# A change to a kernel

A Trainium2 kernel in raw Bass. Each change is traced through the code before it is run; then its result is given, and at the end why.

## The inputs

From the reference program:

~~~python
kernel_name = 'mk_seq_postln_d1_jaxref_r4_40f791'
~~~

The reference program's inputs, by name, type and shape:

~~~text
L0_attn_hidden_states: float32 [16, 512, 256]
L0_attn_Wq: float32 [256, 256]
L0_attn_bq: float32 [256]
L0_attn_Wk: float32 [256, 256]
L0_attn_bk: float32 [256]
L0_attn_Wv: float32 [256, 256]
L0_attn_bv: float32 [256]
L0_attn_Wo: float32 [256, 256]
L0_attn_bo: float32 [256]
L0_ffn_w_gate: float32 [704, 256]
L0_ffn_w_up: float32 [704, 256]
L0_ffn_w_down: float32 [256, 704]
~~~

## The kernel

This version passes the check below. Parts that the changes do not touch are left out, as marked.

~~~python
from contextlib import ExitStack
import concourse.bass as bass
from concourse import mybir
F32 = mybir.dt.float32
F32R = mybir.dt.float32r
BF16 = mybir.dt.bfloat16
U16 = mybir.dt.uint16
U32 = mybir.dt.uint32
I32 = mybir.dt.int32
ALU = mybir.AluOpType
ACT = mybir.ActivationFunctionType
AX_X = mybir.AxisListType.X
P = 128
T = 4
HD = 16
BLK = 16
FEPS = 1e-6
LN_EPS = 1e-5
TINY = 1e-12
SHY = 1.0 + 2.0 ** -22
NEWTON = 3
LN_OPS = 4 + 3 * NEWTON
def need(eng, sem, count):
    if not (isinstance(count, int) and count <= 0):
        eng.wait_ge(sem, count)
def layer_kernel(nc, x_tok, x_feat, Wq, bq, Wk, bk, Wv, bv, Wo, bo, w_ffn, I, out):
    D, TOK = x_feat.shape
    NT = TOK // P
    NS = NT // T
    KC = D // P
    HB = P // HD
    NH = D // HD
    NW = w_ffn.shape[0]
    IC = NW // 3
    IP = IC * P
    DC = IC // KC
    HALF = I // 2
    NB = I // BLK
    XB = D // BLK
    with ExitStack() as ctx:
        def sb(name, shape, dt=F32):
            return ctx.enter_context(nc.sbuf_tensor(name, shape, dt))
        def sem(name):
            return ctx.enter_context(nc.semaphore(name))
# ... lines 45 to 55 left out
        qkv_hi = sb("qkv_hi", [P, KC, 3 * D], F32R)
        qkv_lo = sb("qkv_lo", [P, KC, 3 * D], F32R)
        bias_r = sb("bias_r", [P, 3 * D], F32R)
# ... lines 59 to 63 left out
        SCRATCH = 15552
# ... lines 65 to 68 left out
        def cube_r(a, b):
            at = taken_r[0]
            taken_r[0] = at + a * b
            return rounded[:, at:at + a * b].rearrange("p (a b) -> p a b", a=a)
        def part(words, dt=F32):
            at = taken[0]
            taken[0] = at + words
            assert taken[0] <= SCRATCH
            view = scratch[:, at:at + words]
            return view if dt == F32 else view.bitcast(dt)
        def cube(a, b):
            return part(a * b).rearrange("p (a b) -> p a b", a=a)
        w_qkv = part(KC * 3 * D).rearrange("p (c n) -> p c n", c=KC)
        xt_raw = [cube(KC, P) for _ in range(T)]
        bias_f = scratch[:, taken[0]:taken[0] + 3 * D]
        prob = [part(2 * D) for _ in range(2)]
# ... lines 85 to 99 left out
        w_raw = part(D)
        w_xn = part(D)
        w_bf, w_mg, w_c, w_g = (part(D // 2, BF16) for _ in range(4))
# ... lines 103 to 125 left out
        hg = [part(I // 2, BF16) for _ in range(2)]
        assert taken[0] <= until_x_bo
        bank = [ctx.enter_context(nc.psum_tensor(f"bank{k}", [P, 512], F32)) for k in range(6)]
        wide = ctx.enter_context(nc.psum_tensor("wide", [P, 1024], F32))
        pqk, pv = bank[0:2], bank[2]
        pqt, pkv = bank[3:5], bank[5]
        pc, po = wide[:, 0:512], wide[:, 512:1024]
        pg, pu = [bank[0], bank[2]], [bank[1], bank[3]]
        pxt, pd = bank[4], bank[5]
        ld_qkv, ld_bias, ld_wo, st_out = sem("ld_qkv"), sem("ld_bias"), sem("ld_wo"), [sem(f"st_out{k}") for k in range(T)]
        ld_w = sem("ld_w")
        ld_xt = [sem(f"ld_xt{k}") for k in range(T)]
        ld_x = [sem(f"ld_x{k}") for k in range(T)]
        consts = sem("consts")
        wq_hi_s, wq_lo_s, bias_s = sem("wq_hi_s"), sem("wq_lo_s"), sem("bias_s")
        w_max, w_s2s, w_invs, w_scs, w_xns, w_bfs, w_ands, w_mgs, w_cs, w_gs, w_qs, w_t, w_his, w_los = (
            sem(f"w_{k}") for k in "max s2 inv sc xn bf and mg c g q t hi lo".split())
        a_xhi, a_xlo, a_xbo, a_qk, a_qkv, a_max, a_sub, a_exp, a_v, a_sum, a_eps, a_rec, a_feat = (
            sem(f"a_{k}") for k in "xhi xlo xbo qk qkv max sub exp v sum eps rec feat".split())
        a_post, a_qhi, a_qlo, a_kvm, a_c, a_chi, a_clo, a_out, a_res, a_sm, a_nm, a_sq, a_ln, a_x1 = (
            sem(f"a_{k}") for k in "post qhi qlo kvm c chi clo out res sm nm sq ln x1".split())
        e_max, e_s2s, e_invs, e_scs, e_xns, e_bfs, e_ands, e_mgs, e_cs, e_gs, x_q = (
            sem(f"e_{k}") for k in "max s2 inv sc xn bf and mg c g q".split())
        x_t, x_hi, x_lo = sem("x_t"), sem("x_hi"), sem("x_lo")
        gu_a, gu_b, si_a, si_b, h_a, h_b, h_max, h_s2, h_inv, h_sc, h_xn, h_bf, h_and, h_mg, h_c, h_g, h_q = (
            sem(f"b_{k}") for k in
            "gua gub sia sib ha hb hmax hs2 hinv hsc hxn hbf hand hmg hc hg hq".split())
        h_t, h_hi, h_lo, d_s, y_s, y_sm, y_nm, y_sq, y_ln, y_o = (
            sem(f"b_{k}") for k in "ht hhi hlo d y ysm ynm ysq yln yo".split())
        block = ctx.enter_context(nc.Block())
        A_FROM, A_LOOP, A_TO = -1, (4, NS - 1), NS + 4
        B_FROM, B_LOOP, B_TO = -2, (4, NS - 2), NS + 3
        JOIN = NS + 1
        def live(i, t, ahead=0):
            return not isinstance(i, int) or 0 <= T * i + t + ahead < NT
        def live_seq(i, ahead=0, count=NS):
            return not isinstance(i, int) or 0 <= i + ahead < count
        def pair(i, t, ahead):
            return 2 * i + (t + ahead) // 2, (t + ahead) // 2 % 2
        def run(eng, attention, ffn):
            for i in range(A_FROM, A_LOOP[0]):
                attention(i)
            with eng.Fori(*A_LOOP) as i:
                attention(i)
            for i in range(A_LOOP[1], A_TO):
                for t in range(T):
                    attention(i, [t])
                    if i - JOIN >= B_FROM:
                        ffn(i - JOIN, [t])
            for i in range(A_TO - JOIN, B_LOOP[0]):
                ffn(i)
            with eng.Fori(*B_LOOP) as i:
                ffn(i)
            for i in range(B_LOOP[1], B_TO):
                ffn(i)
        def w_bank(i):
            return pkv if isinstance(i, int) and i > NS else pc
        def rows(m):
            return bass.ds(m * D, D)
        def heads(ap):
            return ap.rearrange("p (h d) -> p h d", d=HD)
        def blocks(ap):
            return ap.rearrange("p (b e) -> p b e", e=BLK)
        def over(ap, n, e=BLK):
            return ap.unsqueeze(2).broadcast_to((P, n, e))
        @block.sync
        def _(sp):
            for k, w in enumerate((Wq, Wk, Wv)):
                sp.dma_start(w_qkv[:, :, k * D:(k + 1) * D],
                             w.rearrange("(c p) n -> p c n", p=P)).then_inc(ld_qkv, 16)
            def loads(i):
                for t in range(T):
                    m = T * i + t
                    if live(i, t):
                        need(sp, a_xhi, m - T + 1)
                        need(sp, a_xlo, m - T + 1)
                        sp.dma_start(xt_raw[t],
                                     x_feat.rearrange("(c p) n -> p c n", p=P)[:, :, bass.ds(m * P, P)]
                                     ).then_inc(ld_xt[t], 16)
                    if live(i, t, -6):
                        s = (t - 6) % T
                        need(sp, a_xbo, m - 6 - T + 1)
                        sp.dma_start(x_in[s], x_tok[bass.ds((m - 6) * P, P), :]).then_inc(ld_x[s], 16)
            loads(0)
            sp.dma_start(wo[:, :, :], Wo.rearrange("(c p) n -> p c n", p=P)).then_inc(ld_wo, 16)
            sp.dma_start(bo_b[:, :], bo.rearrange("(a n) -> a n", a=1).broadcast_to((P, D))).then_inc(ld_wo, 16)
            for i in range(1, A_LOOP[0]):
                loads(i)
            with sp.Fori(*A_LOOP) as i:
                loads(i)
            for i in range(A_LOOP[1], NS + 2):
                loads(i)
            def stores(i):
                for t in range(T):
                    m = T * i + t
                    sp.wait_ge(y_o, m + 1)
                    sp.dma_start(out[bass.ds(m * P, P), :], o_t[t]).then_inc(st_out[t], 16)
            with sp.Fori(0, NS) as i:
                stores(i)
            for t in range(T):
                sp.wait_ge(st_out[t], 16 * NS)
        @block.gpsimd
        def _(pool):
            pool.memset(bias_r[:, :].bitcast(F32), 0.0)
            pool.memset(ones_r[:, :].bitcast(F32), 0.0)
            pool.memset(mask[:, :, :], 1.0)
            pool.memset(ident[:, :], 0.0).then_inc(consts, 1)
            pool.wait_ge(consts, 1)
            pool.memset(ones_r[0:1, :].bitcast(F32), 1.0)
            pool.memset(ones_r[32:33, :].bitcast(F32), 1.0).then_inc(consts, 1)
            pool.wait_ge(consts, 2)
            pool.affine_select(out=ident[:, :], in_=ident[:, :], compare_op=ALU.not_equal, fill=1.0,
                               base=0, pattern=[[-1, P]], channel_multiplier=1).then_inc(consts, 1)
            band = mask[:, :, :].rearrange("p c (h d) -> p c h d", d=HD)
            pool.affine_select(out=band, in_=band, compare_op=ALU.is_ge, fill=0.0, base=0,
                               pattern=[[0, KC], [-HD, HB], [0, HD]], channel_multiplier=1).then_inc(consts, 1)
            pool.wait_ge(consts, 4)
            pool.affine_select(out=band, in_=band, compare_op=ALU.is_ge, fill=0.0, base=HD - 1,
                               pattern=[[0, KC], [HD, HB], [0, HD]], channel_multiplier=-1).then_inc(consts, 1)
            pool.memset(hq[0][:, I:IP], 0.0)
            pool.memset(hq[1][:, I:IP], 0.0).then_inc(consts, 1)
            def attention(i, steps=range(T)):
                for t in steps:
                    m = T * i + t
                    if live(i, t, -2):
                        b = t % 2
                        need(pool, a_rec, m - 1)
                        need(pool, a_post, m - 3)
                        pool.tensor_tensor(heads(feat[b]), heads(prob[b]), over(hrec[b], 2 * NH, HD),
                                           ALU.mult).then_inc(a_feat, 1)
                    if live(i, t, 2):
                        s = (t + 2) % T
                        need(pool, a_xhi, m + 3)
                        need(pool, a_qkv, m + 2 - T + 1)
                        pool.tensor_tensor(xt_lo[s], xt_raw[s], xt_hi[s].bitcast(F32),
                                           ALU.subtract).then_inc(a_xlo, 1)
                    if live(i, t, -6):
                        s = (t - 6) % T
                        if isinstance(i, int) and i < A_LOOP[0]:
                            pool.wait_ge(ld_wo, 32)
                        need(pool, ld_x[s], 16 * (i - 1 if t >= 2 else i - 2) + 16)
                        need(pool, a_res, m - 6 - T + 1)
                        pool.tensor_tensor(x_bo[s], x_in[s], bo_b[:, :], ALU.add).then_inc(a_xbo, 1)
                    if t == 2 and live_seq(i, 0, NW):
                        need(pool, w_mgs, i + 1)
                        need(pool, w_gs, i)
                        pool.tensor_tensor(w_c, w_xn, w_mg, ALU.add).then_inc(w_cs, 1)
                    if t == 0 and live_seq(i, 0, NW):
                        need(pool, w_invs, i + 1)
                        need(pool, w_cs, i)
                        need(pool, w_bfs, i)
                        pool.tensor_tensor(blocks(w_xn), blocks(w_raw), over(w_inv, XB), ALU.mult).then_inc(w_xns, 1)
                    if t == 3 and live_seq(i, 0, NW):
                        need(pool, w_t, i)
                        need(pool, w_scs, i + 1)
                        need(pool, w_gs, i + 1)
                        pool.tensor_tensor(blocks(w_q), blocks(w_g), over(w_sc, XB), ALU.mult).then_inc(w_qs, 1)
            def ffn(i, steps=range(T)):
                for t in steps:
                    m = T * i + t
# ... lines 286 to 305 left out
                    if live(i, t, -1):
# ... lines 307 to 309 left out
                        need(pool, h_inv, m)
                        pool.tensor_tensor(blocks(hxn[b1]), blocks(hid[b1]), over(binv[b1], NB),
                                           ALU.mult).then_inc(h_xn, 1)
                        pool.tensor_scalar(bsc[b1], bmx[b1], 1.0 / 6.0, TINY, ALU.mult, ALU.max).then_inc(h_sc, 1)
                    if live(i, t, -2):
                        need(pool, h_sc, m - 1)
# ... lines 316 to 320 left out
                        p, e = pair(i, t, 5)
                        need(pool, e_invs, p + 1)
                        need(pool, e_cs, p - 1)
                        need(pool, e_bfs, p - 1)
                        pool.tensor_tensor(blocks(e_xn[e]), blocks(res[:, bass.ds(p * 2 * D, 2 * D)]),
                                           over(e_inv[e], 2 * XB), ALU.mult).then_inc(e_xns, 1)
            run(pool, attention, ffn)
        @block.scalar
        def _(act):
            for k, b in enumerate((bq, bk, bv)):
                for row in (0, 32):
                    act.dma_start(bias_f[row:row + 1, k * D:(k + 1) * D],
                                  b.rearrange("(a n) -> a n", a=1)).then_inc(ld_bias, 16)
            act.dma_start(w_raw, w_ffn[0, :, :]).then_inc(ld_w, 16)
            act.wait_ge(ld_qkv, 48)
            act.activation(qkv_hi[:, :, :], w_qkv, ACT.Copy).then_inc(wq_hi_s, 1)
            def row_sums(n, norm, ready, sm):
                at = bass.ds(n + norm * NT, 1)
                need(act, sm, n)
                if norm == 1 and isinstance(n, int) and n == 0:
                    act.wait_ge(a_sm, NT)
                need(act, ready, n + 1)
                act.activation(dump[:, 0, :], res[:, rows(n)], ACT.Copy, accum_out=row_sum[:, at]).then_inc(sm, 1)
            def minus_mean(n, norm, sm, nm):
                at = bass.ds(n + norm * NT, 1)
                need(act, sm, n + 1)
                act.activation(row_nm[:, at], row_sum[:, at], ACT.Copy, scale=-1.0 / D).then_inc(nm, 1)
            def squares(n, norm, nm, sq):
                at = bass.ds(n + norm * NT, 1)
                need(act, sq, n)
                if norm == 1 and isinstance(n, int) and n == 0:
                    act.wait_ge(a_sq, NT)
                need(act, nm, n + 1)
                act.activation(dump[:, 1, :], res[:, rows(n)], ACT.Square, bias=row_nm[:, at],
                               accum_out=row_sq[:, at]).then_inc(sq, 1)
            def normalise(n, dst, ln, count, done):
                need(act, ln, count)
                act.activation(dst, res[:, rows(n)], ACT.Identity, bias=nbias[:, bass.ds(n, 1)],
                               scale=rstd[:, bass.ds(n, 1)]).then_inc(done, 1)
            def attention(i, steps=range(T)):
                for t in steps:
                    m = T * i + t
                    b1 = (t - 1) % 2
                    def q_hi():
                        s = (t - 3) % T
                        need(act, a_post, m - 2)
                        need(act, a_out, m - 3 - T + 1)
                        act.activation(qt_hi[s], pqt[b1][:, 0:KC * P].rearrange("p (c n) -> p c n", c=KC),
                                       ACT.Copy).then_inc(a_qhi, 1)
                    if t < 3 and live(i, t, -3):
                        q_hi()
                    if live(i, t, -1):
                        need(act, a_sub, m)
                        act.activation(prob[b1], prob[b1], ACT.Exp).then_inc(a_exp, 1)
                    if live(i, t, -1):
                        need(act, a_qkv, m)
                        need(act, a_post, m - 2)
                        act.activation(v_sb[b1], pv[:, 0:D], ACT.Copy).then_inc(a_v, 1)
                    if t == 1 and live_seq(i, 0, NW):
                        need(act, w_mgs, i)
                        need(act, w_xns, i + 1)
                        act.activation(w_bf, w_xn, ACT.Copy).then_inc(w_bfs, 1)
                    if t == 1 and live_seq(i, 0, NW) and live_seq(i, 1, NW):
                        need(act, w_max, i + 1)
                        need(act, w_xns, i + 1)
                        act.dma_start(w_raw, w_ffn.rearrange("j p n -> (j p) n")[bass.ds((i + 1) * P, P), :]
                                      ).then_inc(ld_w, 16)
                    if t == 3 and live(i, t, -3):
                        q_hi()
                    if live(i, t, 2):
                        s = (t + 2) % T
                        need(act, ld_xt[s], 16 * (i + 1 if t >= 2 else i) + 16)
                        need(act, a_qkv, m + 2 - T + 1)
                        act.activation(xt_hi[s], xt_raw[s], ACT.Copy).then_inc(a_xhi, 1)
                    if t == 2 and live_seq(i, -1):
                        need(act, a_c, i)
                        need(act, a_out, T * (i - 1))
                        act.activation(c_hi[:, :, :], pc.rearrange("p (c n) -> p c n", c=KC),
                                       ACT.Copy).then_inc(a_chi, 1)
                    if t == 0 and live_seq(i, -1, NW):
                        need(act, w_t, i)
                        act.activation(wf_hi[:, :, bass.ds((i - 1) * P, P)],
                                       w_bank(i)[:, 0:D].rearrange("p (c n) -> p c n", c=KC), ACT.Copy).then_inc(w_his, 1)
                    if live(i, t, -8):
                        squares(m - 8, 0, a_nm, a_sq)
                    if live(i, t, -7):
                        row_sums(m - 7, 0, a_res, a_sm)
                    if live(i, t, -14):
                        normalise(m - 14, res[:, rows(m - 14)], a_ln, LN_OPS * (i - 2 if t >= 2 else i - 3), a_x1)
                    if live(i, t, -7):
                        minus_mean(m - 7, 0, a_sm, a_nm)
            def ffn(i, steps=range(T)):
                for t in steps:
                    m = T * i + t
                    b, b1 = t % 2, (t + 1) % 2
                    if isinstance(i, int) and (i, t) == (-1, 3):
                        act.wait_ge(a_qkv, NT)
                        act.wait_ge(a_xlo, NT)
                    if isinstance(i, int) and (i, t) == (0, 0):
# ... lines 420 to 429 left out
                    if t % 2 == 0 and live(i, t, 4):
                        p, e = pair(i, t, 4)
                        need(act, e_xns, p + 1)
                        need(act, e_mgs, p - 1)
                        act.activation(e_bf[e], e_xn[e], ACT.Copy).then_inc(e_bfs, 1)
                    if live(i, t, -6):
                        squares(m - 6, 1, y_nm, y_sq)
# ... lines 437 to 443 left out
                    if live(i, t, -3):
                        need(act, h_t, m - 2)
                        need(act, d_s, m - 4)
                        act.activation(hqt_hi[b1][:, :, :], wide[:, 0:IP].rearrange("p (c n) -> p c n", c=IC),
                                       ACT.Copy).then_inc(h_hi, 1)
                    if live(i, t, 1):
                        need(act, x_t, m + 2)
                        need(act, gu_b, m)
                        act.activation(xqt_hi[b1][:, :, :], pxt[:, 0:KC * P].rearrange("p (c n) -> p c n", c=KC),
                                       ACT.Copy).then_inc(x_hi, 1)
                    if live(i, t, -5):
                        row_sums(m - 5, 1, y_s, y_sm)
                    if live(i, t, -1):
                        need(act, h_xn, m)
                        need(act, h_mg, m - 2)
                        act.activation(hbf[b1], hxn[b1], ACT.Copy).then_inc(h_bf, 1)
                    if live(i, t, -5):
                        minus_mean(m - 5, 1, y_sm, y_nm)
            run(act, attention, ffn)
        @block.vector
        def _(dve):
            dve.wait_ge(consts, 5)
            dve.wait_ge(wq_hi_s, 1)
            dve.tensor_tensor(qkv_lo[:, :, :], w_qkv, qkv_hi[:, :, :].bitcast(F32), ALU.subtract).then_inc(wq_lo_s, 1)
            dve.wait_ge(ld_bias, 96)
            dve.wait_ge(consts, 1)
            dve.tensor_copy(bias_r[0:1, :], bias_f[0:1, :]).then_inc(bias_s, 1)
            dve.tensor_copy(bias_r[32:33, :], bias_f[32:33, :]).then_inc(bias_s, 1)
            dve.wait_ge(bias_s, 2)
            dve.tensor_tensor(bias_r[32:33, :], bias_f[32:33, :], bias_r[32:33, :].bitcast(F32),
                              ALU.subtract).then_inc(bias_s, 1)
            def layer_norm(k, seq, norm, done, sq):
                at = bass.ds(seq * T, T)
                stat = bass.ds(seq * T + norm * NT, T)
                y = rstd[:, at]
                if k == 0:
                    need(dve, done, seq * LN_OPS)
                    if norm == 1 and isinstance(seq, int) and seq == 0:
                        dve.wait_ge(a_ln, NS * LN_OPS)
                        dve.wait_ge(a_x1, T)
                    need(dve, sq, T * (seq + 1))
                    op = dve.tensor_scalar(ln_v[:, :], row_sq[:, stat], 1.0 / D, LN_EPS, ALU.mult, ALU.add)
                else:
                    dve.wait_ge(done, seq * LN_OPS + k)
                    if k == 1:
                        op = dve.tensor_scalar(ln_h[:, :], ln_v[:, :].bitcast(U32), 1, None,
                                               ALU.logical_shift_right)
                    elif k == 2:
                        op = dve.tensor_scalar(y.bitcast(I32), ln_h[:, :], -1.0, float(0x5F3759DF),
                                               ALU.mult, ALU.add)
                    elif k == LN_OPS - 1:
                        op = dve.tensor_tensor(nbias[:, at], row_nm[:, stat], y, ALU.mult)
                    elif k % 3 == 0:
                        op = dve.scalar_tensor_tensor(ln_t[:, :], y, -0.5, y, ALU.mult, ALU.mult)
                    elif k % 3 == 1:
                        op = dve.tensor_tensor(ln_u[:, :], ln_t[:, :], ln_v[:, :], ALU.mult)
                    else:
                        op = dve.scalar_tensor_tensor(y, ln_u[:, :], 1.5, y, ALU.add, ALU.mult)
                op.then_inc(done, 1)
            def attention(i, steps=range(T)):
                for t in steps:
                    m = T * i + t
                    b, b1 = t % 2, (t - 1) % 2
                    def ln(k):
                        if t < 2 and live_seq(i, -3):
                            k += 7 * t
                            if k < LN_OPS:
                                layer_norm(k, i - 3, 0, a_ln, a_sq)
                    def q_lo():
                        s = (t - 3) % T
                        need(dve, a_qhi, m - 2)
                        need(dve, a_out, m - 3 - T + 1)
                        dve.tensor_tensor(qt_lo[s], pqt[b1][:, 0:KC * P].rearrange("p (c n) -> p c n", c=KC),
                                          qt_hi[s].bitcast(F32), ALU.subtract).then_inc(a_qlo, 1)
                    if t == 1 and live_seq(i, 0, NW):
                        need(dve, w_bfs, i + 1)
                        dve.tensor_scalar(w_bf.bitcast(U16), w_bf.bitcast(U16), 0x7F80, None,
                                          ALU.bitwise_and).then_inc(w_ands, 1)
                    def residual():
                        need(dve, a_xbo, m - 6)
                        need(dve, a_out, m - 6)
                        dve.tensor_tensor(res[:, rows(m - 7)], po[:, 0:D], x_bo[(t - 7) % T],
                                          ALU.add).then_inc(a_res, 1)
                    if t < 3 and live(i, t, -3):
                        q_lo()
                    if t < 3 and live(i, t, -7):
                        residual()
                    ln(0)
                    if t == 3 and live_seq(i, 1, NW):
                        need(dve, ld_w, 16 * (i + 2))
                        need(dve, w_scs, i + 1)
                        need(dve, w_s2s, i + 1)
                        dve.tensor_reduce(w_mx, blocks(w_raw), axis=AX_X, op=ALU.max,
                                          apply_absolute_value=True).then_inc(w_max, 1)
                    if t == 3 and live_seq(i, 0, NW):
                        need(dve, w_cs, i + 1)
                        need(dve, w_qs, i)
                        dve.tensor_tensor(w_g, w_c, w_mg, ALU.subtract).then_inc(w_gs, 1)
                    if live(i, t):
                        need(dve, a_qk, m + 1)
                        need(dve, a_sub, m - 1)
                        dve.tensor_reduce(hmax[b], heads(pqk[b][:, :]), axis=AX_X, op=ALU.max).then_inc(a_max, 1)
                    if t == 3 and live(i, t, -3):
                        q_lo()
                    if t == 3 and live(i, t, -7):
                        residual()
                    ln(1)
                    if t == 3 and live_seq(i, 1, NW):
                        need(dve, w_max, i + 2)
                        need(dve, w_invs, i + 1)
                        dve.tensor_scalar(w_s2, w_mx, SHY / 6.0, TINY * SHY, ALU.mult, ALU.max).then_inc(w_s2s, 1)
                    if t == 0 and live_seq(i, 0, NW):
                        need(dve, w_max, i + 1)
                        need(dve, w_qs, i)
                        dve.tensor_scalar(w_sc, w_mx, 1.0 / 6.0, TINY, ALU.mult, ALU.max).then_inc(w_scs, 1)
                    if live(i, t, -1):
                        need(dve, a_exp, m)
                        need(dve, a_rec, m - 2)
                        dve.tensor_reduce(hsum[b1], heads(prob[b1]), axis=AX_X, op=ALU.add).then_inc(a_sum, 1)
                    ln(2)
                    ln(3)
                    if live(i, t, -1):
                        need(dve, a_sum, m)
                        dve.tensor_scalar(hsum[b1][:, 0:NH], hsum[b1][:, 0:NH], 1.0 + FEPS, FEPS * FEPS,
                                          ALU.mult, ALU.add).then_inc(a_eps, 1)
                        dve.tensor_scalar(hsum[b1][:, NH:], hsum[b1][:, NH:], FEPS, None, ALU.add).then_inc(a_eps, 1)
                    if live(i, t):
                        need(dve, a_max, m + 1)
                        need(dve, a_feat, m - 1)
                        dve.tensor_tensor(heads(prob[b]), heads(pqk[b][:, :]), over(hmax[b], 2 * NH, HD),
                                          ALU.subtract).then_inc(a_sub, 1)
                    ln(4)
                    if t == 1 and live_seq(i, 0, NW):
                        need(dve, w_ands, i + 1)
                        need(dve, w_gs, i)
                        dve.tensor_scalar(w_mg, w_bf, 1.0, 96.0, ALU.max, ALU.mult).then_inc(w_mgs, 1)
                    if live(i, t, -1):
                        need(dve, a_eps, 2 * m)
                        need(dve, a_feat, m - 2)
                        dve.reciprocal(hrec[b1], hsum[b1]).then_inc(a_rec, 1)
                    if t == 1 and live_seq(i, -1):
                        need(dve, a_post, T * i)
                        need(dve, a_c, i - 1)
# ... lines 587 to 593 left out
                    if t == 0 and live_seq(i, -1, NW):
                        need(dve, w_his, i)
                        dve.tensor_tensor(wf_lo[:, :, bass.ds((i - 1) * P, P)],
                                          w_bank(i)[:, 0:D].rearrange("p (c n) -> p c n", c=KC),
                                          wf_hi[:, :, bass.ds((i - 1) * P, P)].bitcast(F32),
                                          ALU.subtract).then_inc(w_los, 1)
                    if t == 2 and live_seq(i, -1):
                        need(dve, a_chi, i)
                        need(dve, a_out, T * (i - 1))
                        dve.tensor_tensor(c_lo[:, :, :], pc.rearrange("p (c n) -> p c n", c=KC),
                                          c_hi[:, :, :].bitcast(F32), ALU.subtract).then_inc(a_clo, 1)
                    ln(6)
            def ffn(i, steps=range(T)):
                for t in steps:
                    m = T * i + t
                    b, b1 = t % 2, (t + 1) % 2
                    if isinstance(i, int) and (i, t) == (-1, 3):
                        dve.wait_ge(a_qkv, NT)
                        dve.wait_ge(a_xlo, NT)
                    if isinstance(i, int) and (i, t) == (0, 0):
# ... lines 614 to 621 left out
                    def ln(k):
                        if t >= 2 and live_seq(i, -2):
                            k += 7 if t == 3 else 0
                            if k < LN_OPS:
                                layer_norm(k, i - 2, 1, y_ln, y_sq)
# ... lines 627 to 640 left out
                    if live(i, t, -1):
                        need(dve, si_b, m)
                        need(dve, h_xn, m - 2)
                        dve.tensor_tensor(hid[b1][:, HALF:I], gated[1], pu[1][:, 0:HALF], ALU.mult).then_inc(h_b, 1)
                    ln(0)
                    if live(i, t, -5):
# ... lines 647 to 667 left out
                    if live(i, t, -1):
                        need(dve, h_max, 2 * m)
                        need(dve, h_inv, m - 2)
                        dve.tensor_scalar(bs2[b1], bmx[b1], SHY / 6.0, TINY * SHY, ALU.mult, ALU.max).then_inc(h_s2, 1)
                    if even and live(i, t, 6):
                        p, e = pair(i, t, 6)
# ... lines 674 to 681 left out
                    if live(i, t, -1):
                        need(dve, h_s2, m)
                        need(dve, h_xn, m - 2)
                        dve.reciprocal(binv[b1], bs2[b1]).then_inc(h_inv, 1)
                    if live(i, t, -2):
                        need(dve, h_c, m - 1)
                        need(dve, h_q, m - 3)
                        dve.tensor_tensor(hg[b], hc[b], hmg[b], ALU.subtract).then_inc(h_g, 1)
                    ln(3)
                    if live(i, t):
# ... lines 692 to 694 left out
                    if even and live(i, t, 4):
                        p, e = pair(i, t, 4)
                        need(dve, e_bfs, p + 1)
                        dve.tensor_scalar(e_bf[e].bitcast(U16), e_bf[e].bitcast(U16), 0x7F80, None,
                                          ALU.bitwise_and).then_inc(e_ands, 1)
                    ln(4)
                    if live(i, t, -3):
                        need(dve, h_hi, m - 2)
                        need(dve, d_s, m - 4)
                        dve.tensor_tensor(hqt_lo[b1][:, :, :], wide[:, 0:IP].rearrange("p (c n) -> p c n", c=IC),
                                          hqt_hi[b1][:, :, :].bitcast(F32), ALU.subtract).then_inc(h_lo, 1)
                    if live(i, t):
                        need(dve, h_a, m + 1)
# ... lines 708 to 712 left out
                    if live(i, t, 1):
                        need(dve, x_hi, m + 2)
                        need(dve, gu_b, m)
                        dve.tensor_tensor(xqt_lo[b1][:, :, :], pxt[:, 0:KC * P].rearrange("p (c n) -> p c n", c=KC),
                                          xqt_hi[b1][:, :, :].bitcast(F32), ALU.subtract).then_inc(x_lo, 1)
                    if live(i, t, -1):
                        need(dve, h_bf, m)
                        dve.tensor_scalar(hbf[b1].bitcast(U16), hbf[b1].bitcast(U16), 0x7F80, None,
                                          ALU.bitwise_and).then_inc(h_and, 1)
                    ln(6)
                    if odd and live(i, t, 3):
                        p, e = pair(i, t, 3)
                        need(dve, e_cs, p + 1)
                        need(dve, x_q, 2 * (p - 1))
                        dve.tensor_tensor(e_g[e], e_c[e], e_mg[e], ALU.subtract).then_inc(e_gs, 1)
                    if live(i, t, -1):
                        need(dve, h_and, m)
                        need(dve, h_c, m - 2)
                        need(dve, h_g, m - 2)
                        dve.tensor_scalar(hmg[b1], hbf[b1], 1.0, 96.0, ALU.max, ALU.mult).then_inc(h_mg, 1)
            run(dve, attention, ffn)
        @block.tensor
        def _(pe):
            def three(dst, x_hi_ap, x_lo_ap, w_hi_ap, w_lo_ap, chunks, first=True):
                terms = [(x, w, c) for c in range(chunks)
                         for x, w in ((x_hi_ap, w_hi_ap), (x_hi_ap, w_lo_ap), (x_lo_ap, w_hi_ap))]
                for n, (x, w, c) in enumerate(terms):
                    last = pe.matmul(dst, x(c), w(c), start=first and n == 0, stop=n == len(terms) - 1)
                return last
            pe.wait_ge(consts, 3)
            pe.wait_ge(wq_lo_s, 1)
            pe.wait_ge(bias_s, 3)
            pe.wait_ge(ld_wo, 32)
            def qkv(dst, t, lo, hi):
                pe.matmul(dst, ones_r[:, :], bias_r[:, lo:hi], start=True, stop=False)
                return three(dst, lambda c: xt_hi[t][:, c, :], lambda c: xt_lo[t][:, c, :],
                             lambda c: qkv_hi[:, c, lo:hi], lambda c: qkv_lo[:, c, lo:hi], KC, first=False)
            def attention(i, steps=range(T)):
                for t in steps:
                    m = T * i + t
                    b = t % 2
                    def out_step():
                        s = (t - 7) % T
                        need(pe, a_qlo, m - 6)
                        need(pe, a_clo, i - 1 if t < 3 else i)
                        need(pe, a_res, m - 7)
                        three(po[:, 0:D], lambda c: qt_hi[s][:, c, :], lambda c: qt_lo[s][:, c, :],
                              lambda c: c_hi[:, c, :], lambda c: c_lo[:, c, :], KC).then_inc(a_out, 1)
                    if t < 3 and live(i, t, -7):
                        out_step()
                    if live(i, t):
                        need(pe, a_xlo, m + 1)
                        need(pe, a_sub, m - 1)
                        qkv(pqk[b][:, :], t, 0, 2 * D).then_inc(a_qk, 1)
                    if t == 3 and live(i, t, -7):
                        out_step()
                    if t == 0 and live_seq(i, -1, NW):
                        need(pe, w_qs, i)
                        need(pe, a_clo, min(i - 2, NS) if isinstance(i, int) else i - 2)
                        for c in range(KC):
                            last = pe.transpose(w_bank(i)[:, c * P:(c + 1) * P], w_q[:, c * P:(c + 1) * P], ident[:, :])
                        last.then_inc(w_t, 1)
                    if t == 2 and live_seq(i, -1):
                        need(pe, a_kvm, i)
                        need(pe, w_los, min(i, NW) if isinstance(i, int) else i)
                        for c in range(KC):
                            last = pe.matmul(pc[:, c * D:(c + 1) * D], kv_m[:, c, :], wo[:, c, :],
                                             start=True, stop=True)
                        last.then_inc(a_c, 1)
                    if live(i, t):
                        need(pe, a_v, m)
                        qkv(pv[:, 0:D], t, 2 * D, 3 * D).then_inc(a_qkv, 1)
                    if live(i, t, -2):
                        s = (t - 2) % T
                        need(pe, a_feat, m - 1)
                        need(pe, a_v, m - 1)
                        need(pe, a_qlo, m - 3)
                        if s == 0:
                            need(pe, a_kvm, i)
                        for c in range(KC):
                            pe.transpose(pqt[b][:, c * P:(c + 1) * P], feat[b][:, c * P:(c + 1) * P], ident[:, :])
                        for c in range(KC):
                            last = pe.matmul(pkv[:, c * P:(c + 1) * P], v_sb[b][:, c * P:(c + 1) * P],
                                             feat[b][:, D + c * P:D + (c + 1) * P],
                                             start=s == 0 and c == 0, stop=s == T - 1, skip_group_check=True)
                        last.then_inc(a_post, 1)
            def gate_up(h, b):
                for dst, at in ((pg[h], 0), (pu[h], IP)):
                    cols = slice(at + h * HALF, at + (h + 1) * HALF)
                    last = three(dst[:, 0:HALF], lambda c: xqt_hi[b][:, c, :], lambda c: xqt_lo[b][:, c, :],
                                 lambda c: wf_hi[:, c, cols], lambda c: wf_lo[:, c, cols], KC)
                return last
            def down(w):
                return lambda k: w[:, k // DC, 2 * IP + (k % DC) * D:2 * IP + (k % DC + 1) * D]
            def ffn(i, steps=range(T)):
                for t in steps:
                    m = T * i + t
                    b, b1 = t % 2, (t + 1) % 2
                    if isinstance(i, int) and (i, t) == (-1, 3):
                        pe.wait_ge(a_qlo, NT)
                    if isinstance(i, int) and (i, t) == (0, 0):
                        pe.wait_ge(a_sub, NT)
                        pe.wait_ge(a_v, NT)
                        pe.wait_ge(w_los, 2 * IC)
                    if isinstance(i, int) and (i, t) == (0, 3):
                        pe.wait_ge(a_res, NT)
                        pe.wait_ge(a_clo, NS)
                        pe.wait_ge(w_los, NS)
                        pe.wait_ge(consts, 6)
                    if isinstance(i, int) and (i, t) == (1, 0):
                        pe.wait_ge(w_los, NW)
                    if live(i, t):
                        need(pe, x_lo, m + 1)
# ... lines 826 to 850 left out
_ATTN = [f"L0_attn_{n}" for n in ("Wq", "bq", "Wk", "bk", "Wv", "bv", "Wo", "bo")]
def ffn_pieces(np, gate, up, down):
    hidden, width = gate.shape
    chunks = -(-hidden // P)
    pad = np.zeros((chunks * P - hidden, width), gate.dtype)
    padded = np.concatenate([down, np.zeros((width, chunks * P - hidden), down.dtype)], axis=1)
    by_half = padded.reshape(width // P, P, 2, chunks // 2, P).transpose(3, 0, 1, 2, 4)
    rows = np.concatenate([gate, pad, up, pad, by_half.reshape(chunks * P, width)])
    return np.ascontiguousarray(rows.reshape(3 * chunks, P, width))
def kernel(**inputs):
# ... lines 861 to 871 left out
    args = [nc.dram_tensor(n, a.shape, mybir.dt.from_np(a.dtype), kind="ExternalInput").ap()
            for n, a in arrays.items()]
    out = nc.dram_tensor("out", tokens.shape, F32, kind="ExternalOutput").ap()
# ... lines 875 to 878 left out
~~~

## The check

Each version is built for the chip and then run in the instruction-level simulator with its race detector on. The run must end, and the outputs must be finite and agree with the reference within bounds. A version can fail by a data race, a semaphore race, a deadlock, NaN or inf, wrong values, a read of memory that it has not written, or a refusal by the build. The simulator fills memory that was never written with NaN and refuses most reads of bytes that still belong to an earlier tile.

## Change 1, to the kernel above

~~~diff
--- before.py
+++ after.py
@@ -132,7 +132,7 @@
         pc, po = wide[:, 0:512], wide[:, 512:1024]
         pg, pu = [bank[0], bank[2]], [bank[1], bank[3]]
         pxt, pd = bank[4], bank[5]
-        ld_qkv, ld_bias, ld_wo, st_out = sem("ld_qkv"), sem("ld_bias"), sem("ld_wo"), [sem(f"st_out{k}") for k in range(T)]
+        ld_qkv, ld_bias, ld_wo, st_out = [sem(f"ld_qkv{k}") for k in range(3)], sem("ld_bias"), sem("ld_wo"), [sem(f"st_out{k}") for k in range(T)]
         ld_w = sem("ld_w")
         ld_xt = [sem(f"ld_xt{k}") for k in range(T)]
         ld_x = [sem(f"ld_x{k}") for k in range(T)]
@@ -192,9 +192,9 @@
         def _(sp):
             for k, w in enumerate((Wq, Wk, Wv)):
                 sp.dma_start(w_qkv[:, :, k * D:(k + 1) * D],
-                             w.rearrange("(c p) n -> p c n", p=P)).then_inc(ld_qkv, 16)
-            def loads(i):
-                for t in range(T):
+                             w.rearrange("(c p) n -> p c n", p=P)).then_inc(ld_qkv[k], 16)
+            def loads(i, steps=range(T)):
+                for t in steps:
                     m = T * i + t
                     if live(i, t):
                         need(sp, a_xhi, m - T + 1)
@@ -206,7 +206,13 @@
                         s = (t - 6) % T
                         need(sp, a_xbo, m - 6 - T + 1)
                         sp.dma_start(x_in[s], x_tok[bass.ds((m - 6) * P, P), :]).then_inc(ld_x[s], 16)
-            loads(0)
+            loads(0, [0])
+            for k, b in enumerate((bq, bk, bv)):
+                sp.dma_start(bias_f[0:33:32, k * D:(k + 1) * D],
+                             b.rearrange("(a n) -> a n", a=1).broadcast_to((2, D))).then_inc(ld_bias, 16)
+            loads(0, [1, 2])
+            sp.dma_start(w_raw, w_ffn[0, :, :]).then_inc(ld_w, 16)
+            loads(0, [3])
             sp.dma_start(wo[:, :, :], Wo.rearrange("(c p) n -> p c n", p=P)).then_inc(ld_wo, 16)
             sp.dma_start(bo_b[:, :], bo.rearrange("(a n) -> a n", a=1).broadcast_to((P, D))).then_inc(ld_wo, 16)
             for i in range(1, A_LOOP[0]):
@@ -244,6 +250,14 @@
                                pattern=[[0, KC], [HD, HB], [0, HD]], channel_multiplier=-1).then_inc(consts, 1)
             pool.memset(hq[0][:, I:IP], 0.0)
             pool.memset(hq[1][:, I:IP], 0.0).then_inc(consts, 1)
+            pool.wait_ge(consts, 6)
+            pool.wait_ge(ld_bias, 48)
+            pool.tensor_copy(bias_r[0:1, :], bias_f[0:1, :]).then_inc(bias_s, 1)
+            pool.tensor_copy(bias_r[32:33, :], bias_f[32:33, :]).then_inc(bias_s, 1)
+            pool.wait_ge(bias_s, 2)
+            pool.tensor_tensor(bias_r[32:33, :], bias_f[32:33, :], bias_r[32:33, :].bitcast(F32),
+                               ALU.subtract).then_inc(bias_s, 1)
+            pool.wait_ge(bias_s, 3)
             def attention(i, steps=range(T)):
                 for t in steps:
                     m = T * i + t
@@ -327,13 +341,10 @@
             run(pool, attention, ffn)
         @block.scalar
         def _(act):
-            for k, b in enumerate((bq, bk, bv)):
-                for row in (0, 32):
-                    act.dma_start(bias_f[row:row + 1, k * D:(k + 1) * D],
-                                  b.rearrange("(a n) -> a n", a=1)).then_inc(ld_bias, 16)
-            act.dma_start(w_raw, w_ffn[0, :, :]).then_inc(ld_w, 16)
-            act.wait_ge(ld_qkv, 48)
-            act.activation(qkv_hi[:, :, :], w_qkv, ACT.Copy).then_inc(wq_hi_s, 1)
+            for k in range(3):
+                cols = slice(k * D, (k + 1) * D)
+                act.wait_ge(ld_qkv[k], 16)
+                act.activation(qkv_hi[:, :, cols], w_qkv[:, :, cols], ACT.Copy).then_inc(wq_hi_s, 1)
             def row_sums(n, norm, ready, sm):
                 at = bass.ds(n + norm * NT, 1)
                 need(act, sm, n)
@@ -367,11 +378,6 @@
                         need(act, a_out, m - 3 - T + 1)
                         act.activation(qt_hi[s], pqt[b1][:, 0:KC * P].rearrange("p (c n) -> p c n", c=KC),
                                        ACT.Copy).then_inc(a_qhi, 1)
-                    if t < 3 and live(i, t, -3):
-                        q_hi()
-                    if live(i, t, -1):
-                        need(act, a_sub, m)
-                        act.activation(prob[b1], prob[b1], ACT.Exp).then_inc(a_exp, 1)
                     if live(i, t, -1):
                         need(act, a_qkv, m)
                         need(act, a_post, m - 2)
@@ -385,6 +391,11 @@
                         need(act, w_xns, i + 1)
                         act.dma_start(w_raw, w_ffn.rearrange("j p n -> (j p) n")[bass.ds((i + 1) * P, P), :]
                                       ).then_inc(ld_w, 16)
+                    if t < 3 and live(i, t, -3):
+                        q_hi()
+                    if live(i, t, -1):
+                        need(act, a_sub, m)
+                        act.activation(prob[b1], prob[b1], ACT.Exp).then_inc(a_exp, 1)
                     if t == 3 and live(i, t, -3):
                         q_hi()
                     if live(i, t, 2):
@@ -463,15 +474,11 @@
         @block.vector
         def _(dve):
             dve.wait_ge(consts, 5)
-            dve.wait_ge(wq_hi_s, 1)
-            dve.tensor_tensor(qkv_lo[:, :, :], w_qkv, qkv_hi[:, :, :].bitcast(F32), ALU.subtract).then_inc(wq_lo_s, 1)
-            dve.wait_ge(ld_bias, 96)
-            dve.wait_ge(consts, 1)
-            dve.tensor_copy(bias_r[0:1, :], bias_f[0:1, :]).then_inc(bias_s, 1)
-            dve.tensor_copy(bias_r[32:33, :], bias_f[32:33, :]).then_inc(bias_s, 1)
-            dve.wait_ge(bias_s, 2)
-            dve.tensor_tensor(bias_r[32:33, :], bias_f[32:33, :], bias_r[32:33, :].bitcast(F32),
-                              ALU.subtract).then_inc(bias_s, 1)
+            for k in range(3):
+                cols = slice(k * D, (k + 1) * D)
+                dve.wait_ge(wq_hi_s, k + 1)
+                dve.tensor_tensor(qkv_lo[:, :, cols], w_qkv[:, :, cols], qkv_hi[:, :, cols].bitcast(F32),
+                                  ALU.subtract).then_inc(wq_lo_s, 1)
             def layer_norm(k, seq, norm, done, sq):
                 at = bass.ds(seq * T, T)
                 stat = bass.ds(seq * T + norm * NT, T)
@@ -515,10 +522,6 @@
                         need(dve, a_out, m - 3 - T + 1)
                         dve.tensor_tensor(qt_lo[s], pqt[b1][:, 0:KC * P].rearrange("p (c n) -> p c n", c=KC),
                                           qt_hi[s].bitcast(F32), ALU.subtract).then_inc(a_qlo, 1)
-                    if t == 1 and live_seq(i, 0, NW):
-                        need(dve, w_bfs, i + 1)
-                        dve.tensor_scalar(w_bf.bitcast(U16), w_bf.bitcast(U16), 0x7F80, None,
-                                          ALU.bitwise_and).then_inc(w_ands, 1)
                     def residual():
                         need(dve, a_xbo, m - 6)
                         need(dve, a_out, m - 6)
@@ -543,10 +546,6 @@
                         need(dve, a_qk, m + 1)
                         need(dve, a_sub, m - 1)
                         dve.tensor_reduce(hmax[b], heads(pqk[b][:, :]), axis=AX_X, op=ALU.max).then_inc(a_max, 1)
-                    if t == 3 and live(i, t, -3):
-                        q_lo()
-                    if t == 3 and live(i, t, -7):
-                        residual()
                     ln(1)
                     if t == 3 and live_seq(i, 1, NW):
                         need(dve, w_max, i + 2)
@@ -560,7 +559,15 @@
                         need(dve, a_exp, m)
                         need(dve, a_rec, m - 2)
                         dve.tensor_reduce(hsum[b1], heads(prob[b1]), axis=AX_X, op=ALU.add).then_inc(a_sum, 1)
+                    if t == 3 and live(i, t, -7):
+                        residual()
+                    if t == 3 and live(i, t, -3):
+                        q_lo()
                     ln(2)
+                    if t == 1 and live_seq(i, 0, NW):
+                        need(dve, w_bfs, i + 1)
+                        dve.tensor_scalar(w_bf.bitcast(U16), w_bf.bitcast(U16), 0x7F80, None,
+                                          ALU.bitwise_and).then_inc(w_ands, 1)
                     ln(3)
                     if live(i, t, -1):
                         need(dve, a_sum, m)
@@ -740,9 +747,8 @@
                     last = pe.matmul(dst, x(c), w(c), start=first and n == 0, stop=n == len(terms) - 1)
                 return last
             pe.wait_ge(consts, 3)
-            pe.wait_ge(wq_lo_s, 1)
+            pe.wait_ge(wq_lo_s, 2)
             pe.wait_ge(bias_s, 3)
-            pe.wait_ge(ld_wo, 32)
             def qkv(dst, t, lo, hi):
                 pe.matmul(dst, ones_r[:, :], bias_r[:, lo:hi], start=True, stop=False)
                 return three(dst, lambda c: xt_hi[t][:, c, :], lambda c: xt_lo[t][:, c, :],
@@ -772,16 +778,20 @@
                         for c in range(KC):
                             last = pe.transpose(w_bank(i)[:, c * P:(c + 1) * P], w_q[:, c * P:(c + 1) * P], ident[:, :])
                         last.then_inc(w_t, 1)
+                    if live(i, t):
+                        if isinstance(i, int) and (i, t) == (0, 0):
+                            pe.wait_ge(wq_lo_s, 3)
+                        need(pe, a_v, m)
+                        qkv(pv[:, 0:D], t, 2 * D, 3 * D).then_inc(a_qkv, 1)
                     if t == 2 and live_seq(i, -1):
+                        if isinstance(i, int) and i < A_LOOP[0]:
+                            pe.wait_ge(ld_wo, 32)
                         need(pe, a_kvm, i)
                         need(pe, w_los, min(i, NW) if isinstance(i, int) else i)
                         for c in range(KC):
                             last = pe.matmul(pc[:, c * D:(c + 1) * D], kv_m[:, c, :], wo[:, c, :],
                                              start=True, stop=True)
                         last.then_inc(a_c, 1)
-                    if live(i, t):
-                        need(pe, a_v, m)
-                        qkv(pv[:, 0:D], t, 2 * D, 3 * D).then_inc(a_qkv, 1)
                     if live(i, t, -2):
                         s = (t - 2) % T
                         need(pe, a_feat, m - 1)
~~~

### Trace

1. Hunks in order.
 - Semaphores: `ld_qkv` becomes a list of three.
 - SP: one `ld_qkv[k]` per weight. `loads` takes `steps`. The three bias DMAs, with destination `bias_f[0:33:32, ...]`, and the `w_raw` load move here.
 - Pool: two copies and a subtract into `bias_r`, after waits on `consts` 6 and `ld_bias` 48.
 - Act: the bias and `w_raw` DMAs go. `qkv_hi` is split into three column ranges. `q_hi` (t<3) and `Exp` move below the `v_sb` copy, `w_bf` and the `w_raw` reload.
 - DVE: `qkv_lo` is split in three and the bias work goes. `w_ands` moves after `ln(2)`. The t==3 `residual`/`q_lo` pair moves after `hsum` and swaps.
 - PE: starts on `wq_lo_s` 2, waits for 3 before the first `pv`, and waits on `ld_wo` at the `wo` use. `pv` moves before the `pc` matmuls.

2. Does splitting the weights leave a column unordered? Act writes columns kD to (k+1)D after `ld_qkv[k]` reaches 16, which is the DMA's full count. DVE waits `wq_hi_s` k+1. The first `qkv(pqk...)` reads columns 0 to 2D and needs `wq_lo_s` 2, which also implies the two hi slices. The `pv` product reads 2D to 3D. Its first trip is (0,0), since i=-1 gives m=-4..-1, which is not live. There `pe.wait_ge(wq_lo_s, 3)` precedes it, and later trips follow on PE. Closed.

3. Is the bias chain whole? Three DMAs add 48 in all, and Pool waits for 48, so no partial count can pass; the Trainium skill's page on DMA says only the full count means all data landed. The destination steps partitions through dim 0, 0 then 32, two rows, matching a source of shape (2, D). The DMA page takes the partition from dim 0, and the exact-one-row rule for dim 0 is stated for compute engines. The Pool operands are single rows starting at 0 and 32, all in SBUF, so its lack of a PSUM port does not matter.

4. Pool's zeroing of `bias_r` and its rewrite of rows 0 and 32 are on one engine. `pool.wait_ge(consts, 6)` is met only after the later memsets complete, and the earlier `pool.wait_ge(consts, 1)` also sits behind the zeroing. Between the copies and the subtract stands `bias_s` 2, which needs both copies. The subtract updates row 32 from `bias_f` and the rounded row, as DVE did, with an F32R output. PE still waits `bias_s` 3.

5. Does `bias_f` collide with `prob`? It lies over the first 3D words of the two `prob` buffers, and DVE's own reads of it used to precede its first write there. Now Pool reads it. DVE's first `prob[0]` write waits `a_qk` 1, PE's first `qkv` waits `bias_s` 3, and Pool increments that after its last read. The order survives through PE.

6. `w_raw` and `ld_w`: SP adds the first 16. DVE at (-1,3) waits 16 and reduces. Act's reload at (0,1) waits `w_max` 1 and `w_xns` 1, so the second increment follows the first wait and both readers. SP reaches the `w_raw` DMA without blocking: in `loads(0, ...)` the counts m-3 are at most 0, and `need` drops them. The pieces [0], [1,2], [3] cover all four steps once.

7. `ld_wo`: PE's first use of `wo` is i=1, t=2, where i is an int below 4, so it waits for 32. Pool has its own wait for `bo_b`. Trips 2 and 3 repeat the wait and later ones follow it.

8. Can Act deadlock with `Exp` behind `w_bf` at t=1? DVE (i,1) waits at `hsum` for `a_exp`, hence now for `w_bf`, which needs `w_xns` i+1 from Pool (i,0), which needs `w_invs` i+1. The line computing `w_inv` is left out. The earlier DVE code put `need(dve, w_bfs, i + 1)` near the head of (i,1), ahead of `hsum`, and that version ran, so `w_inv` cannot sit later in that DVE step. Pool (i,0) asks for `a_xhi` m+3, from Act (i,0), and nothing from Act (i,1). `w_max` i+1 comes from DVE (i-1,3). No cycle.

9. `v_sb` first: at step m it needs `a_qkv` m and `a_post` m-2, both from PE step m-1. With m=9: `a_qkv` 9 and `a_post` 7 come from PE step 8, whose post needs `a_feat` 7 (Pool step 8, after DVE step 7's `a_rec`) and `a_v` 7. None needs Act step 9. PE's `pv` at step 9 then needs `a_v` 9, now available earlier.

10. Does any reader rely on `Exp` or `q_hi` preceding `v_sb`? `hsum` waits `a_exp`, `feat` waits `a_rec` after it, and `q_lo` waits `a_qhi`. PE's rewrite of `pqt` waits `a_qlo` m-3. Each names its own semaphore.

11. DVE at t==3, m=4i+3: `residual` needs `a_out` m-6, from PE's `out_step` of this step, after `qk` (which needs `a_sub` m-1 from an earlier DVE step) and `a_clo` i from DVE (i,2). `hsum` before it needs Act's `Exp`, which asks for `a_sub` m. Act's t==3 `q_hi` waits the same `a_out` after `Exp`. For m=11 (i=2): `a_out` 5 needs `a_clo` 2, `a_qlo` 5 and `a_res` 4, all from earlier steps. At i=1 `residual` is skipped, since m-7 is 0 only at m=7, (1,3), where `a_out` 1 needs `a_clo` 1 from (1,2). No cycle. `ln` does nothing at t=3.

12. `w_ands` after `ln(2)` still comes before `w_mg`, which waits `w_ands` i+1. Act's next `w_bf` write waits `w_mgs`.

13. PE's `pv` before `pc` at t=2: bank 2 and `wide[:, 0:512]` are different banks. `pv` needs `a_v` m from Act's early copy, while Act's `c_hi`, which waits `a_c` i, stands after it. The `pc` waits on `a_kvm` and `w_los` are unchanged. The last trips past NS skip `pv`.

14. In the tail, attention and ffn steps alternate on each engine. The ffn bodies are partly left out, but no moved line crosses a step boundary. Two more semaphores bring the printed total to little over 100.

15. No fault was found. The riskiest new access is Pool's read of `bias_f` under `prob`, closed by `pe.wait_ge(bias_s, 3)` ahead of `a_qk`. Some doubt remains over the strided-partition DMA in the builder. The forecast is a pass.

Verdict before the run: it passes the check (chance of passing: 88 in 100).

### Result

The version passed the check.

## Why change 1 passed

A near version failed with a data race:

~~~text
RaceCondition: Serialization hazard (Pool instruction with Q7 core 2 reading SBUF partitions 32-47 then Pool instruction with Q7 core 0 reading SBUF partitions 32-47): the earlier instruction is Pool instruction #14 and engine Pool is only synchronized with Pool instructions through #13 when the current instruction issues; two Q7 cores both reading, or both writing, the same 16 SBUF partitions at the same time can corrupt data and hang the Pool engine (seen on trn2 hardware). Make the Pool engine wait for the earlier instruction's completion before it issues the current one.
Earlier instruction:
[cut]
~~~

From that version to this one:

~~~diff
--- before.py
+++ after.py
@@ -251,4 +251,5 @@
             pool.memset(hq[0][:, I:IP], 0.0)
             pool.memset(hq[1][:, I:IP], 0.0).then_inc(consts, 1)
+            pool.wait_ge(consts, 6)
             pool.wait_ge(ld_bias, 48)
             pool.tensor_copy(bias_r[0:1, :], bias_f[0:1, :]).then_inc(bias_s, 1)
@@ -257,4 +258,5 @@
             pool.tensor_tensor(bias_r[32:33, :], bias_f[32:33, :], bias_r[32:33, :].bitcast(F32),
                                ALU.subtract).then_inc(bias_s, 1)
+            pool.wait_ge(bias_s, 3)
             def attention(i, steps=range(T)):
                 for t in steps:
~~~

The riskiest place is Pool's new work on row 32. Pool's Q7 cores are counted from an operand's start partition. A full-height instruction therefore serves partitions 32-47 with core 2, and one starting at `bias_f[32:33, :]` serves them with core 0.

The message gives the deciding rule: two cores both reading, or both writing, the same 16 partitions must not overlap. The Trainium skill's GPSIMD page adds that consecutive Pool instructions are no barrier between cores.

`consts` reaches 6 only when all the setup has completed, so `pool.wait_ge(consts, 6)` keeps this right. Without it, Pool's own last wait on its setup is `pool.wait_ge(consts, 4)`, which leaves the second `band` `affine_select` open. That instruction reads all partitions. The likely pair is that select (core 2), then `pool.tensor_copy(bias_r[32:33, :], bias_f[32:33, :])` (core 0); the message does not name them. `ld_bias` orders a DMA, not Pool.

`pool.wait_ge(bias_s, 3)` guards the reverse meeting, a row-32 subtract followed by full-height attention work. The shown message does not reach that pair; removing this line alone was not run.

The trace in hindsight. The forecast was right. Step 4 came nearest: it quoted `pool.wait_ge(consts, 6)` but used it for write order into `bias_r`. The core hazard, and the purpose of `pool.wait_ge(bias_s, 3)` on Pool, were not reached. Step 15 named the `bias_f` overlay as riskiest; the near version broke over Pool's cores, not over that overlay.

Step 11 is false in "At i=1 `residual` is skipped": at (1,3), m=7 and m-7=0, which is live, so it runs and waits `a_out` 1. The no-cycle finding survives. Step 8 rested on the left-out `w_inv` line. The build and simulator accept the strided `bias_f[0:33:32, ...]` DMA, which settles step 15's doubt there; nothing was run on a chip.

To carry over. When small-row work starting at a nonzero partition is moved onto Pool, check that Pool itself waits for the completion of full-height Pool instructions before it, and that later full-height ones wait for it, even where they touch different tensors.
